# A change to a kernel

A Trainium2 kernel in raw Bass. Each change is traced through the code before it is run; then its result is given, and at the end why.

## The inputs

From the reference program:

~~~python
kernel_name = 'mk_seq_preln_d1_jaxref_r4_0b0ce3'
~~~

The reference program's inputs, by name, type and shape:

~~~text
L0_attn_x: float32 [4, 2048, 256]
L0_attn_splat_centers: float32 [16, 16, 16]
L0_attn_splat_deltas: float32 [16, 16, 16]
L0_attn_splat_log_scales: float32 [16, 16]
L0_attn_splat_log_amplitudes: float32 [16, 16]
L0_attn_movement_scale: float32 []
L0_attn_temperature: float32 []
L0_attn_qkv_w: float32 [768, 256]
L0_attn_out_w: float32 [256, 256]
L0_ffn_W_r: float32 [256, 256]
L0_ffn_W_k: float32 [256, 256]
L0_ffn_W_v: float32 [256, 256]
L0_ffn_mu_r: float32 [256]
L0_ffn_mu_k: float32 [256]
~~~

## The kernel

This version passes the check below. Parts that the changes do not touch are left out, as marked.

~~~python
from contextlib import ExitStack
import itertools
import concourse.bass as bass
from concourse import mybir
ALU = mybir.AluOpType
ACT = mybir.ActivationFunctionType
AX = mybir.AxisListType
F32 = mybir.dt.float32
F32R = mybir.dt.float32r
I32 = mybir.dt.int32
P = 128
S = 16
HEADS = 4
CHUNK = 512
NB = 4
NC = 4
KT = 16
SLICES = 8
TT = 4
HALVES = 2
STAGES = 4
UNITS = NB * STAGES * NC
TICKS = UNITS * KT
RING = 3
PROB_SLOTS = 4
# ... lines 26 to 35 left out
SHIFT_ROW = TERMS * S
ROWS = SHIFT_ROW + 1
PREP_STEPS = ("k0", "q0", "value0", "dist_k0", "dist_q0", "k1", "q1", "value1", "dist_k1", "dist_q1")
LATE_STEPS = ("k1", "q1", "dist_k1", "dist_q1")
FFN_STEPS = ("out0", "out1", "turn0", "turn1", "r0", "r1", "k0", "k1", "v0", "v1")
FFN_AFTER = {"out1": (("out0", 0),), "turn0": (("out1", 4),), "turn1": (("turn0", 0),), "r0": (("turn1", 4),), "r1": (("r0", 0),),
             "k0": (("r1", 0),), "k1": (("k0", 0),), "v0": (("k1", 2),), "v1": (("v0", 0),)}
# ... lines 43 to 57 left out
EVENT_TICKS = TICKS + 24
# ... lines 59 to 61 left out
FIRST = ("turn00", "turn01", "k0", "q0", "value00", "value01", "turn10", "turn11", "k1", "value10", "value11",
         "q1", "dist_k0", "dist_q0", "turn20", "turn21", "k2", "dist_k1", "dist_q1", "q2", "value20", "value21",
         "turn30", "turn31", "k3", "dist_k2", "dist_q2", "q3", "value30", "value31", "dist_k3", "dist_q3")
FIRST_NO = {name: n for n, name in enumerate(FIRST)}
FIRST_PARTS = 8
FIRST_EXPS = 4
# ... lines 68 to 73 stand in the diff
        for s in range(STAGES):
            if b == NB - 1 and s >= 2:
                continue
            order += [(b, s, i) for i in range(NC)]
    for i in range(NC):
        order += [(NB - 1, 2, i), (NB - 1, 3, i)]
    return order
UNIT = unit_order()
UNIT_OF = {which: u for u, which in enumerate(UNIT)}
FIRST_UNIT = {(b, s): min(UNIT_OF[b, s, i] for i in range(NC)) for b in range(NB) for s in range(STAGES)}
FINAL_UNIT = {(b, s): max(UNIT_OF[b, s, i] for i in range(NC)) for b in range(NB) for s in range(STAGES)}
def name_of(gap):
    return 3 * (gap // 2) if gap % 2 else 3 * (gap // 2) - 1
GAPS = 2 * (TICKS - 1) // 3 + 2
def max_gap(u):
    gap = 0
    while name_of(gap) < KT * (u - 1) + 4:
        gap += 2
    return gap
def steps_of(task):
    if task == LAST_BUT:
# ... lines 95 to 100 left out
def crosses_unit(gap):
    return {KT - 1: 1, 0: -1}.get((3 * (gap // 2) - 1) % KT, 0)
def rate_of(gap):
    tick = name_of(gap)
# ... lines 105 to 109 left out
def lay_side_work():
# ... lines 111 to 115 left out
    def done(task, name):
        return name not in left[task]
    def after(task, name, ticks=0):
# ... lines 119 to 140 left out
        return max(after(task, of, ticks) for of, ticks in FFN_AFTER[name])
# ... lines 142 to 155 left out
    credit, pair, spent = 0.0, 0.0, 0.0
    for gap in range(2, GAPS):
        tick = name_of(gap)
# ... lines 159 to 188 left out
PIECES_AT, SPAN, STEP_NO, PREPS, FFNS = lay_side_work()
# ... lines 190 to 195 left out
def end(task, name):
    return SPAN[task, name][1]
# ... lines 198 to 221 left out
    for tick, item in placed:
# ... lines 223 to 229 left out
def stage_tick(b, s):
    before = (b, s - 2) if s >= 2 else (b - 1, s + 2)
    tick = KT * (FINAL_UNIT[before] + 1) + 2 if before in FINAL_UNIT else KT + 4
    if b or s >= 2:
        tick = max([tick] + [split_tick(*weighed(b, s, i), 1) + 4 for i in range(NC)])
    if b:
        tick = max(tick, end(("prep", b, NC - 1), "value1") + 3)
    last = KT * FIRST_UNIT[b, s] - 12
    tick = next((t for t in range(tick, last) if not any(t <= begin(task, "out0") - 5 < t + 9 for task in FFNS)), tick)
    assert tick < KT * FIRST_UNIT[b, s] - 10, (b, s, tick)
# ... lines 240 to 245 left out
def queries_tick(u):
    b, s, i = UNIT[u]
    tick = max_tick(b, s) if u == FIRST_UNIT[b, s] else KT * (u - 1) + 1
    which = weighed(b, s, i)
    if which:
        tick = max(tick, split_tick(*which, 1) + 3)
    assert tick < KT * u - 5, (u, tick)
    return tick
LATER_STAGES = sorted([which for which in FIRST_UNIT if which != (0, 0)], key=FIRST_UNIT.get)
STAGE_NO = {which: n for n, which in enumerate(sorted(FIRST_UNIT, key=FIRST_UNIT.get))}
STAGE_AT = beside((part_tick(b, s, i), (b, s, i)) for b, s in LATER_STAGES for i in range(NC))
# ... lines 257 to 262 stand in the diff
def norm_tick(task):
    return max(begin(task, "k0") - 5, 1)
def x_tick(task):
    n = NORMED.index(task)
    return max(begin(task, "k0") - 24, norm_tick(NORMED[n - 1]) + 2 if n else 0)
# ... lines 268 to 275 left out
V_AT = beside((end(task, "value1") + 2, task) for task in NORMED)
FFN_AT = beside((begin(task, "out0") - 5, task) for task in FFNS)
FFN_LN_AT = beside((end(task, "out1") + (1, 1, 2, 3)[part], (task, part)) for task in FFNS for part in range(4))
MIX_AT = beside((later(end(task, "turn1") + (1, 1, 2, 3)[part]), (task, part)) for task in FFNS if task != LAST_BUT for part in range(4))
GATE_AT = beside((gap_of(end(task, name)), (task, name)) for task in FFNS if task != LAST_BUT for name in ("r0", "r1"))
DONE_AT = beside((end(task, "v1") + 1, task) for task in FFNS if task != LAST_BUT)
# ... lines 282 to 286 left out
    for task, name, part in PIECES_AT.get(name_of(gap), ()):
# ... lines 288 to 298 left out
def values_in(gap):
    m, odd = divmod(gap, 2)
# ... lines 301 to 306 left out
        self.before, self.steps = before, 0
# ... lines 308 to 312 left out
def preln_block(nc, x, x_columns, qkv_wT, out_wT, r_wT, k_wT, v_wT, cen_hds, del_hds, cen_hsd, del_hsd,
                log_scales, log_amps, movement, temperature, mu_r, mu_k, ident_in, headmask_in, out):
    D = x.shape[2]
    T = x.shape[1]
    assert x.shape == (NB, NC * CHUNK, HALVES * P)
    with ExitStack() as ctx:
        def sb(name, shape, dt=F32):
            return ctx.enter_context(nc.sbuf_tensor(name, shape, dt))
        def sem(name):
            return ctx.enter_context(nc.semaphore(name))
        wqkv = sb("wqkv", [P, HALVES, 3 * D])
        wout = sb("wout", [P, HALVES, D])
        wout_last = sb("wout_last", [P, 2, D])
        wr = sb("wr", [P, HALVES, D])
        wk = sb("wk", [P, HALVES, D])
        wv = sb("wv", [P, HALVES, D])
# ... lines 329 to 341 left out
        mu = sb("mu", [P, 2, HALVES])
# ... lines 343 to 350 left out
        o_raw = sb("o_raw", [P, 2, CHUNK])
        den_all = sb("den_all", [P, CHUNK])
# ... lines 353 to 363 left out
        attn = sb("attn", [P, HALVES, CHUNK])
        x_ffn = sb("x_ffn", [P, 2, TT, D])
        h_ffn = sb("h_ffn", [P, TT, D])
        h2_t = sb("h2_t", [P, HALVES, 1 + CHUNK])
        mixed_r = sb("mixed_r", [P, HALVES, CHUNK])
        mixed_k = sb("mixed_k", [P, HALVES, CHUNK])
        tmp = sb("tmp", [P, 2, CHUNK])
        k_act = sb("k_act", [P, HALVES, CHUNK])
        gate_in = sb("gate_in", [P, TT, D])
        gate = sb("gate", [P, TT, D])
# ... lines 374 to 383 left out
        ps_scores = ctx.enter_context(nc.psum_tensor("ps_scores", [P, RING, 2, CHUNK], F32))
        ps_pv = ctx.enter_context(nc.psum_tensor("ps_pv", [P, CHUNK], F32))
        ps_step = ctx.enter_context(nc.psum_tensor("ps_step", [P, CHUNK], F32))
        banks = [ps_scores[:, n // 2, n % 2, :] for n in range(6)] + [ps_pv[:, :], ps_step[:, :]]
# ... lines 388 to 398 left out
        v_kept = nc.dram_tensor("v_kept", [NB, STAGES, T, HEADS * S], F32, kind="Internal").ap()
        attn_kept = nc.dram_tensor("attn_kept", [NB, D, T], F32, kind="Internal").ap()
# ... lines 401 to 424 left out
        step_mm = sem("step_mm")
        step_free = sem("step_free")
# ... lines 427 to 440 left out
        pv_done = sem("pv_done")
        pv_free = sem("pv_free")
        den_spread = sem("den_spread")
        den_inverted = sem("den_inverted")
        scaled = sem("scaled")
        attn_stored = [sem("attn_stored_even"), sem("attn_stored_odd")]
        attn_loaded = sem("attn_loaded")
# ... lines 448 to 451 left out
        finished = sem("finished")
        out_stored = sem("out_stored")
        last_mm = sem("last_mm")
        last_copied = sem("last_copied")
# ... lines 456 to 462 stand in the diff
        max_free = sem("max_free")
        max_stored = sem("max_stored")
        MIX = 9
        MAX_TILES = KT * (HEADS * NC + 1)
        MAX_FREED = KT * (HEADS * (NC + 1) + 1)
# ... lines 468 to 470 left out
        ATTN = 16 * 4
# ... lines 472 to 485 left out
        def x_rows_of(what, b, i):
            return what[b, i * CHUNK:(i + 1) * CHUNK, :].rearrange("(n p) d -> p n d", p=P)
        last_tmp = [tmp[:, 0, :], tmp[:, 1, :], qk[:, 0, :], qk[:, 1, :]]
        block = ctx.enter_context(nc.Block())
        @block.sync
        def _(sp):
            def store_parts(b, i, half, before):
                rows = slice(half * P, (half + 1) * P)
                at = slice(i * CHUNK, (i + 1) * CHUNK)
# ... lines 495 to 501 left out
            def store_v(b, i, of, stored):
                for s in range(STAGES):
                    rows = v_kept[b, s, i * CHUNK:(i + 1) * CHUNK, :].rearrange("(n p) e -> p n e", p=P)
                    sp.dma_start(out=rows, in_=of[:, :, HEADS * S * s:HEADS * S * (s + 1)]).then_inc(stored, 16)
            def aug_rows(dram, b, s, at, e):
                half, odd = s // 2, s % 2
                rows = dram[b, half * P:(half + 1) * P, :, at]
# ... lines 509 to 513 left out
            def load_q(u, loaded):
                b, s, i = UNIT[u]
                at = slice(i * CHUNK, (i + 1) * CHUNK)
# ... lines 517 to 522 left out
            def load_v(b, s, first, count):
                odd = s % 2
                rows = v_kept[b, s, first * P:(first + count) * P, :].rearrange("(n p) e -> p n e", p=P)
                to = vals[:, odd, first:first + count, S * odd:S * odd + S, :].rearrange("p n d c -> p n (d c)")
# ... lines 527 to 531 left out
            def max_pass(b, s, u):
                sp.wait_ge(k_loaded[s % 2], LOADS_K * NC * stage_count(b, s))
                stage = STAGE_NO[b, s]
                half, odd = s // 2, s % 2
# ... lines 536 to 557 left out
            for e in range(2):
                rows = k_aug[64 * e + SHIFT_ROW:64 * e + ROWS, :, :, :].rearrange("p a b t -> p (a b t)").bitcast(F32)
# ... lines 560 to 564 left out
            for which in range(2):
                for c in range(HEADS):
                    rows = slice(32 * c + S * which, 32 * c + S * which + S)
                    sp.dma_start(out=wout_last[rows, which, :], in_=out_wT[P + rows.start:P + rows.stop, :]).then_inc(ffn_weights_loaded, 16)
            for i in range(NC + 1):
# ... lines 570 to 575 left out
                if i:
# ... lines 577 to 581 left out
                    sp.wait_ge(first_v_stored[(i - 1) % 2], 16 * STAGES * ((i + 1) // 2))
# ... lines 583 to 593 left out
            def store_attn(u):
                b, s, i = UNIT[u]
                half, odd = s // 2, s % 2
                sp.wait_ge(scaled, u + 1)
                for c in range(HEADS):
                    row = half * P + 32 * c + S * odd
                    sp.dma_start(out=attn_kept[b, row:row + S, i * CHUNK:(i + 1) * CHUNK],
                                 in_=o_raw[32 * c + S * odd:32 * c + S * odd + S, u % 2, :]).then_inc(attn_stored[u % 2], 16)
            for tick in range(EVENT_TICKS):
                for task in X_AT.get(tick, ()):
                    sp.wait_ge(prep_ln, ln_before(task))
                    b, i = task[1:]
                    at = slice(i * CHUNK, (i + 1) * CHUNK)
                    sp.dma_start(out=x_prep[:, :, :], in_=x[b, at, :].rearrange("(p n) d -> p n d", n=TT)).then_inc(x_loaded, 16)
                    if NORM_NO[task] == 1:
                        sp.wait_ge(first_mm, FIRST_NO["turn01"] + 1)
                    else:
                        before = (NORMED[NORM_NO[task] - 3], "value1") if NORM_NO[task] > 2 else (PREPS[0], "q1")
# ... lines 612 to 618 stand in the diff
                    sp.wait_ge(step_free, STEP_NO[task, "value1"] + 1)
                    store_v(*task[1:], v_rows, v_stored)
                for b, s, i in STAGE_AT.get(tick, ()):
                    before = (b, s - 2) if s >= 2 else (b - 1, s + 2)
                    sp.wait_ge(parts_stored, stored_count(b, s, NC - 1) if b or s >= 2 else PARTS * FIRST_PARTS)
                    if b:
                        sp.wait_ge(v_stored, 16 * STAGES * NC * b)
                    if before in FINAL_UNIT:
                        sp.wait_ge(scores_ready, 2 * KT * (FINAL_UNIT[before] + 1))
                        sp.wait_ge(pv_done, FINAL_UNIT[before] + 1)
                    load_k(b, s, slice(i * CHUNK, (i + 1) * CHUNK))
# ... lines 630 to 633 left out
                for u in QUERIES_AT.get(tick, ()):
                    b, s, i = UNIT[u]
                    sp.wait_ge(parts_stored, stored_count(b, s, i))
                    if u >= 2:
                        sp.wait_ge(scores_ready, 2 * KT * (u - 1))
                    load_q(u, q_loaded[u % 2])
                for task in FFN_AT.get(tick, ()):
                    n = FFN_NO[task]
                    b, i = task[1:]
                    if n >= 2:
                        sp.wait_ge(finished, n - 1)
                    sp.dma_start(out=x_ffn[:, n % 2, :, :], in_=x_rows_of(x, b, i)).then_inc(x_ffn_loaded[n % 2], 16)
                    done = max(UNIT_OF[b, s, i] for s in range(STAGES))
                    for odd in range(2):
                        sp.wait_ge(attn_stored[odd], ATTN * ((done - odd) // 2 + 1))
                    if n:
                        sp.wait_ge(step_mm, STEP_NO[FFNS[n - 1], "out1"] + 1)
                    sp.dma_start(out=attn[:, :, :], in_=attn_kept[b, :, i * CHUNK:(i + 1) * CHUNK].rearrange("(a p) t -> p a t", p=P)
                                 ).then_inc(attn_loaded, 16)
                for task in STATS_OUT_AT.get(tick, ()):
                    sp.wait_ge(prep_ln, ln_before(task) + STAT_STEPS)
                    sp.dma_start(out=norm_rows.rearrange("w (p n) -> p w n", n=TT), in_=norm[:, :, :]).then_inc(norm_stored, 16)
# ... lines 656 to 682 stand in the diff
                u, kt, pair = g // (2 * KT), g % (2 * KT) // 2, g % 2
                b, s, _ = UNIT[u]
                if g % (2 * KT) == 0:
                    pe.wait_ge(q_loaded[u % 2], LOADS_Q * (u // 2 + 1))
                    if u and u == FIRST_UNIT[b, s]:
# ... lines 688 to 690 left out
                for e in range(2):
                    rows = slice(64 * e, 64 * e + ROWS)
                    mm = pe.matmul(ps_scores[:, g % RING, e, :], k_aug[rows, s % 2, pair, kt * P:(kt + 1) * P],
                                   q_aug[rows, u % 2, pair, :], start=True, stop=True)
                mm.then_inc(scores_ready, 1)
            def values(tick, slices):
                u, kt = tick // KT, tick % KT
                b, s, _ = UNIT[u]
                at = slice(slices[0] * CHUNK // SLICES, (slices[-1] + 1) * CHUNK // SLICES)
                if slices[0] == 0:
                    pe.wait_ge(probs_ready, 2 * tick + 2)
                if kt == 0 and slices[0] == 0:
                    if u:
                        pe.wait_ge(pv_free, u)
# ... lines 705 to 709 left out
                for c in range(HEADS):
                    mm = pe.matmul(ps_pv[32 * c:32 * c + 32, at], vals[:, s % 2, kt, :, c], probs[:, tick % PROB_SLOTS, c, at],
                                   start=(kt == 0), stop=(kt == KT - 1))
                if kt == KT - 1:
                    mm.then_inc(pv_done, 1)
            def turn(src, half, bank):
                for n in range(TT):
                    mm = pe.transpose(bank[:, n * P:(n + 1) * P], src[:, n, half * P:(half + 1) * P], ident[:, :])
                return mm
            def rows_out(lhs, w, n, cols, bank):
                at = n % 2 * D
                for half in range(HALVES):
                    mm = pe.matmul(bank[:, at:at + D], lhs[:, half, n * P:(n + 1) * P], w[:, half, cols:cols + D],
                                   start=(half == 0), stop=(half == HALVES - 1))
                return mm
# ... lines 725 to 730 left out
            def quarters(out, lhs, rhs, start, stop):
                for c in range(4):
                    mm = pe.matmul(out[32 * c:32 * c + 32, :], lhs[:, 32 * c:32 * c + 32], rhs, start=start, stop=stop)
# ... lines 734 to 736 left out
            def rows_in_quarters(lhs, w, pair, first, last, cols):
                n, half, at = columns_of(first, last)
                rows = (2 * pair + n) * P
                return quarters(ps_step[:, n * D + at.start:n * D + at.stop], lhs[:, half, rows:rows + P],
                                w[:, half, cols + at.start:cols + at.stop], first == 0, last == 7)
            def columns_in_quarters(w, cols, rhs, first, last):
                n, half, at = columns_of(first, last)
                at = slice(n * D + at.start, n * D + at.stop)
                return quarters(ps_step[:, at], w[:, half, cols:cols + P], rhs[:, half, at], first == 0, last == 7)
            def distances_in_quarters(side, index, first, last):
                at = slice(first * P, (last + 1) * P)
                for c in range(4):
                    mm = pe.matmul(ps_step[32 * c:32 * c + 32, at], packed_w[:, index, 32 * c:32 * c + 32],
                                   packed[:, side, c // 2, at], start=True, stop=True)
                return mm
            def prep_piece(task, name, first, last):
# ... lines 753 to 756 left out
                index = int(name[-1])
                if kind == "prep" and name == "k0" and first == 0:
                    pe.wait_ge(prep_ln, ln_before(task) + NORM_STEPS)
                if name.startswith("value"):
                    mm = rows_in_quarters(src, wqkv, index, first, last, 2 * D)
                elif name.startswith("dist"):
# ... lines 763 to 767 left out
                    mm = distances_in_quarters(side, index, first, last)
                else:
                    cols = (0 if name[0] == "q" else D) + index * P
                    mm = columns_in_quarters(wqkv, cols, src, first, last)
                if last == pieces_of(name) - 1:
                    mm.then_inc(step_mm, 1)
            def ffn_product(name, part, bank):
                index = int(name[-1])
# ... lines 776 to 784 left out
            def ffn_piece(task, name, first, last):
# ... lines 786 to 800 left out
                index = int(name[-1])
                if name.startswith("turn"):
                    mm = turn(h_ffn, index, ps_step[:, :])
                elif name.startswith("out"):
                    mm = rows_in_quarters(attn, wout, index, first, last, 0)
                elif name.startswith("r"):
                    mm = rows_in_quarters(mixed_r, wr, index, first, last, 0)
                elif name.startswith("k"):
                    mm = columns_in_quarters(wk, index * P, mixed_k, first, last)
                else:
                    mm = rows_in_quarters(k_act, wv, index, first, last, 0)
                if last == pieces_of(name) - 1:
                    mm.then_inc(step_mm, 1)
            def max_pass(b, s, u, gap):
# ... lines 815 to 818 left out
                with pe.Fori(0, KT) as qt:
                    pe.wait_ge(max_free, MAX_FREED * stage + (HEADS * (NC + 1) + 1) * qt + 1)
                    pe.wait_ge(max_q_loaded, 32 * (KT * stage + qt + 1) + again)
                    for c in range(HEADS):
                        rows = slice(64 * (c % 2), 64 * (c % 2) + SHIFT_ROW)
# ... lines 824 to 852 left out
            def first_project(which, i):
# ... lines 854 to 856 left out
                for half in range(HALVES):
                    mm = columns_out(wqkv, D if which == "k" else 0, first_t[i][:, half, :], half, bank)
                mm.then_inc(first_mm, 1)
            def first_values(i):
                for pair in range(2):
                    bank = first_bank(f"value{i}{pair}")
                    for n in range(2):
                        mm = rows_out(first_t[i], wqkv, 2 * pair + n, 2 * D, bank)
# ... lines 865 to 885 left out
            for half in range(HALVES):
                mm = pe.matmul(ps_setup[0:1, half * P:(half + 1) * P], bound[:, half:half + 1], ident[:, :],
# ... lines 888 to 914 left out
            for gap in range(GAPS):
# ... lines 916 to 918 left out
                for g in range(3 * gap, min(3 * gap + 3, 2 * TICKS)):
# ... lines 920 to 934 left out
            n = FFN_NO[LAST]
            def closing(name, bank):
                for part in range(1 if name.startswith("turn") else 2):
                    mm = ffn_product(name, part, banks[bank])
                mm.then_inc(last_mm, 1)
# ... lines 940 to 949 stand in the diff
                    mm = pe.matmul(banks[t][:, 0:D], o_raw[:, (UNITS - 1) % 2, t * P:(t + 1) * P], wout_last[:, 1, :],
# ... lines 951 to 964 stand in the diff
            closing("turn1", 5)
            pe.wait_ge(last_evicted, 2)
# ... lines 967 to 983 stand in the diff
                           (params[:, 0:1], movement.broadcast_to([P, 1])), (inv_var[:, :], log_scales),
                           (cen_t[:, :, :], cen_hds.rearrange("(a p) s -> p a s", p=P)),
                           (del_t[:, :, :], del_hds.rearrange("(a p) s -> p a s", p=P)),
                           (cen_n[:, :, :], cen_hsd.rearrange("(a p) s -> p a s", p=P)),
                           (del_n[:, :, :], del_hsd.rearrange("(a p) s -> p a s", p=P)),
                           (mu[:, 0, :], mu_r), (mu[:, 1, :], mu_k)):
                act.dma_start(out=to, in_=of).then_inc(consts_loaded, 16)
# ... lines 991 to 995 left out
            def copy(name, to, func=ACT.Copy):
                bank = banks[FIRST_NO[name] % 8]
                act.wait_ge(first_mm, FIRST_NO[name] + 1)
                act.activation(to, bank if len(to.shape) == 2 else bank.rearrange("p (n d) -> p n d", d=D), func).then_inc(first_copied, 1)
# ... lines 1000 to 1008 left out
            def first_values(i):
                if i >= 2:
                    act.wait_ge(first_v_stored[i % 2], 16 * STAGES * (i // 2))
                for pair in range(2):
                    copy(f"value{i}{pair}", first_v[i % 2][:, 2 * pair:2 * pair + 2, :])
            def first_weights(i):
                act.wait_ge(first_summed, 2 * (i + 1))
                act.activation(weight[:, :, :], weight[:, :, :], ACT.Exp, scale=inv_var[:, 0:1]).then_inc(weighted, 1)
# ... lines 1017 to 1041 left out
            for gap in range(GAPS):
                for g in range(3 * gap, min(3 * gap + 3, 2 * TICKS)):
                    exponentials(g)
                for task, name in GATE_AT.get(gap, ()):
                    two = slice(2 * int(name[1]), 2 * int(name[1]) + 2)
                    act.wait_ge(step_mm, STEP_NO[task, name] + 1)
                    act.activation(gate[:, two, :], ps_step[:, :].rearrange("p (n d) -> p n d", d=D), ACT.Tanh, scale=0.5).then_inc(step_free, 1)
                for task, half, side in WEIGH_AT.get(gap, ()):
                    act.wait_ge(step_free, STEP_NO[task, f"dist_{'kq'[side]}{half}"] + 1)
                    act.activation(weight[:, side, :], weight[:, side, :], ACT.Exp, scale=inv_var[:, half:half + 1]).then_inc(weighted, 1)
            def last_turned(first):
                for half in range(HALVES):
                    act.wait_ge(last_mm, first + half)
                    act.activation(h2_t[:, half, 1:1 + CHUNK], banks[4 + half], ACT.Copy).then_inc(last_copied, 1)
            def last_old(which):
# ... lines 1057 to 1066 stand in the diff
            before = FFNS[FFN_NO[LAST_BUT] - 1]
            act.wait_ge(last_mixed, 1)
            last_turned(1)
# ... lines 1070 to 1089 stand in the diff
            for pair, bank in ((0, 4), (1, 5)):
                act.wait_ge(last_mm, 15 + pair)
                last_gate(pair, bank)
        @block.gpsimd
        def _(pool):
            pool.memset(wout_last[:, :, :], 0.0).then_inc(zeros_set, 1)
            pool.wait_ge(zeros_set, 1)
            for odd in range(2):
                pool.memset(vals[:, odd, :, S * (1 - odd):S * (2 - odd), :], 1.0).then_inc(zeros_set, 1)
                pool.wait_ge(zeros_set, odd + 2)
            pool.memset(packed_w[:, :, :], 0.0).then_inc(packed_set, 1)
            for tick in range(TICKS):
                for task, name in EVICT_AT.get(tick, ()):
                    if (task, name) in SQUARE_NO:
                        side = int(name[0] == "q")
                        pool.wait_ge(step_free, STEP_NO[task, name] + 1)
# ... lines 1106 to 1109 left out
                        for c in range(4):
                            b, a = divmod(c, 2)
                            of = qk[32 * c:32 * c + 32, side, :]
                            pool.tensor_tensor(packed[64 * a + 32:64 * a + 64, side, b, :], of, of, ALU.mult).then_inc(squared, 1)
                            pool.wait_ge(squared, 4 * SQUARE_NO[task, name] + c + 1)
                    if task[0] == "ffn" and name in ("k0", "k1"):
                        half = int(name[1])
# ... lines 1117 to 1129 stand in the diff
        def _(v):
            def newton(ln_v, ln_y, ln_a, steps_sem, n, rounds):
                for _ in range(rounds):
                    v.wait_ge(steps_sem, n.total())
                    v.tensor_tensor(ln_a, ln_y, ln_y, ALU.mult).then_inc(steps_sem, n.step())
                    v.wait_ge(steps_sem, n.total())
                    v.scalar_tensor_tensor(out=ln_a, in0=ln_a, scalar=-0.5, in1=ln_v, op0=ALU.mult, op1=ALU.mult).then_inc(steps_sem, n.step())
                    v.wait_ge(steps_sem, n.total())
                    v.scalar_tensor_tensor(out=ln_y, in0=ln_a, scalar=1.5, in1=ln_y, op0=ALU.add, op1=ALU.mult).then_inc(steps_sem, n.step())
            def rsqrt_seed(moments, ln_v, ln_y, ln_a, steps_sem, n):
                v.wait_ge(steps_sem, n.total())
                v.tensor_scalar(ln_v, moments[:, :, 1], LN_EPS, None, ALU.add).then_inc(steps_sem, n.step())
# ... lines 1142 to 1144 left out
                v.tensor_scalar(ln_y.bitcast(I32), ln_a.bitcast(I32), -1.0, float(RSQRT_SEED), ALU.mult, ALU.add
                                ).then_inc(steps_sem, n.step())
            def layernorm(kind, nth, xin, h, steps_sem, part):
                stats, moments, ln_v, ln_y, ln_a = ln_tiles[kind]
                base = LN_STEPS * nth
# ... lines 1150 to 1199 left out
            def first_layernorms(chunks, loaded, steps_sem):
                tiles = [(i, t) for i in chunks for t in range(TT)]
                at = slice(TT * (chunks[0] - 1), TT * (chunks[-1] - 1) + TT)
# ... lines 1203 to 1239 left out
            def sum_squares(dst, bank, half):
                return v.tensor_scalar(dst, bank, cen_sq[:, half:half + 1], 0.0, ALU.add, ALU.max)
            def first_sum(name, slot):
                v.wait_ge(first_mm, FIRST_NO[name] + 1)
                sum_squares(weight[:, slot, :], banks[FIRST_NO[name] % 8], 0).then_inc(first_summed, 1)
            def evict_prep(task, name):
                v.wait_ge(step_mm, STEP_NO[task, name] + 1)
                bank = ps_step[:, :]
                index = int(name[-1])
                if name.startswith("value"):
                    if index == 0:
                        if NORM_NO[task] == 1:
                            v.wait_ge(first_v_stored[0], 16 * STAGES * NC // 2)
                        else:
                            v.wait_ge(v_stored, 16 * STAGES * (NORM_NO[task] - 1))
                    v.tensor_copy(v_rows[:, 2 * index:2 * index + 2, :], bank.rearrange("p (n d) -> p n d", d=D)).then_inc(step_free, 1)
                elif name.startswith("dist"):
                    side = int(name[5] == "q")
                    if name[5] == "k":
                        v.wait_ge(split_steps, 2 * PARTS_BEFORE[task, index])
                    sum_squares(weight[:, side, :], bank, index).then_inc(step_free, 1)
                else:
                    v.tensor_copy(qk[:, int(name[0] == "q"), :], bank).then_inc(step_free, 1)
            def relu(half, bank):
                return v.tensor_scalar(k_act[:, half, :], bank, 0.0, None, ALU.max)
            def relu_squared(half, bank, nth):
# ... lines 1266 to 1274 stand in the diff
                                              op0=ALU.mult, op1=ALU.add)
            def evict_ffn(task, name):
                n = FFN_NO[task]
                if name == "out0":
                    v.wait_ge(x_ffn_loaded[n % 2], 16 * (n // 2 + 1))
                v.wait_ge(step_mm, STEP_NO[task, name] + 1)
                index = int(name[-1])
                bank = ps_step[:, :]
                if name.startswith("out"):
                    rows = x_ffn[:, n % 2, 2 * index:2 * index + 2, :]
                    v.tensor_tensor(rows, bank.rearrange("p (n d) -> p n d", d=D), rows, ALU.add).then_inc(step_free, 1)
                elif name.startswith("turn"):
                    if index == 0:
                        v.wait_ge(mix_steps, MIX * n)
                        carry(task).then_inc(mix_steps, 1)
                        v.wait_ge(mix_steps, MIX * n + 1)
                    v.tensor_copy(h2_t[:, index, 1:1 + CHUNK], bank).then_inc(step_free, 1)
                elif name.startswith("k"):
                    relu(index, bank).then_inc(step_free, 1)
                elif name.startswith("v"):
# ... lines 1295 to 1301 stand in the diff
                return v.tensor_copy(h2_t[:, :, 0:1], h2_t[:, :, CHUNK:CHUNK + 1])
            def mixed(part, old):
                which, half = divmod(part, 2)
                return v.scalar_tensor_tensor(out=(mixed_r, mixed_k)[which][:, half, :], in0=h2_t[:, half, 1:1 + CHUNK],
                                              scalar=mu[:, which, half:half + 1], in1=old, op0=ALU.mult, op1=ALU.add)
            def mix(task, part):
                n = Count(MIX * FFN_NO[task] + 1 + 2 * part)
                which, half = divmod(part, 2)
                v.wait_ge(step_free, STEP_NO[task, "turn1"] + 1)
                v.wait_ge(mix_steps, n.total())
                v.tensor_scalar(tmp[:, part % 2, :], h2_t[:, half, 0:CHUNK], one_minus_mu[:, which, half:half + 1], None,
                                ALU.mult).then_inc(mix_steps, n.step())
                v.wait_ge(mix_steps, n.total())
                mixed(part, tmp[:, part % 2, :]).then_inc(mix_steps, n.step())
            def take(u):
                v.wait_ge(pv_done, u + 1)
                if u >= 2:
                    v.wait_ge(attn_stored[u % 2], ATTN * (u // 2))
                v.tensor_copy(o_raw[:, u % 2, :], ps_pv[:, :]).then_inc(pv_free, 1)
            def spread(u):
                v.wait_ge(pv_free, u + 1)
                if u:
                    v.wait_ge(scaled, u)
                v.transpose(den_all[:, :], o_raw[:, u % 2, :]).then_inc(den_spread, 1)
            def invert(u):
                one = 0 if UNIT[u][1] % 2 else S
                v.wait_ge(den_spread, u + 1)
                v.reciprocal(den_columns[:, :], den_all[:, one:CHUNK:32]).then_inc(den_inverted, 1)
            def replicate(u, at):
                blocks = slice(at.start // 32, at.stop // 32)
                columns = den_columns[:, blocks].unsqueeze(2).broadcast_to([P, blocks.stop - blocks.start, 32])
                return v.transpose(den_all[:, at].rearrange("p (n t) -> p n t", t=32), columns)
# ... lines 1334 to 1393 left out
            for half in range(HALVES):
                v.tensor_scalar(shift[:, half, :], bound[:, half:half + 1].broadcast_to([P, CHUNK]), -1.0, None,
                                ALU.mult).then_inc(setup_dve, n.step())
# ... lines 1397 to 1402 left out
            assert n.steps == SETUP_STEPS, n.steps
# ... lines 1404 to 1412 left out
            for half in range(HALVES):
                for c in range(4):
                    heads, a = slice(32 * c, 32 * c + 32), c % 2
# ... lines 1416 to 1420 left out
            for tick in range(EVENT_TICKS):
                for stage in MAX_AT.get(tick, ()):
                    with v.If(unsafe == 1):
                        max_pass(*stage, FIRST_UNIT[stage])
                for task, name in EVICT_AT.get(tick, ()):
                    if task[0] != "ffn":
# ... lines 1427 to 1433 stand in the diff
                for u in LEAVE_AT.get(tick - 1, ()):
                    invert(u)
                    v.wait_ge(den_inverted, INVERT_STEPS * u + 1)
                    replicate(u, slice(0, CHUNK)).then_inc(den_inverted, 1)
                for u in LEAVE_AT.get(tick - LEFT_TICKS + 1, ()):
                    v.wait_ge(den_inverted, INVERT_STEPS * (u + 1))
                    v.tensor_tensor(o_raw[:, u % 2, :], o_raw[:, u % 2, :], den_all[:, :], ALU.mult).then_inc(scaled, 1)
                for task, part in MIX_AT.get(tick, ()):
                    mix(task, part)
                for task in DONE_AT.get(tick, ()):
                    n = FFN_NO[task]
                    v.wait_ge(step_free, STEP_NO[task, "v1"] + 1)
                    finish(n, slice(0, TT)).then_inc(finished, 1)
# ... lines 1447 to 1450 left out
                for task, part in FFN_LN_AT.get(tick, ()):
                    n = FFN_NO[task]
                    if part == 0:
                        v.wait_ge(step_free, STEP_NO[task, "out1"] + 1)
                    layernorm("ffn", n, x_ffn[:, n % 2, :, :], h_ffn, ffn_ln, part)
                for task, half, side in SPLIT_AT.get(tick, ()):
                    late_split(task, half, side)
            n = FFN_NO[LAST]
            v.wait_ge(mix_steps, MIX * (n - 1))
# ... lines 1460 to 1473 stand in the diff
                rows = x_ffn[:, n % 2, 2 * pair:2 * pair + 2, :]
                v.tensor_tensor(rows, ps_scores[:, pair, :, 0:D], rows, ALU.add).then_inc(last_evicted, 1)
# ... lines 1476 to 1504 stand in the diff
SETUP_SHIFT = 22
SETUP_STEPS = 24
def kernel(L0_attn_x, L0_attn_splat_centers, L0_attn_splat_deltas, L0_attn_splat_log_scales,
           L0_attn_splat_log_amplitudes, L0_attn_movement_scale, L0_attn_temperature, L0_attn_qkv_w,
# ... lines 1509 to 1521 left out
    def by_stage(w):
        v = np.asarray(w)[2 * heads * hd:].reshape(HALVES, HEADS, 2, hd, -1)
# ... lines 1524 to 1553 left out
~~~

## The check

Each version is built for the chip and then run in the instruction-level simulator with its race detector on. The run must end, and the outputs must be finite and agree with the reference within bounds. A version can fail by a data race, a semaphore race, a deadlock, NaN or inf, wrong values, a read of memory that it has not written, or a refusal by the build. The simulator fills memory that was never written with NaN and refuses most reads of bytes that still belong to an earlier tile.

## Change 1, to the kernel above

~~~diff
--- before.py
+++ after.py
@@ -68,6 +68,7 @@
 WARM = 22
 LAST_BUT = ("ffn", NB - 1, NC - 2)
 LAST = ("ffn", NB - 1, NC - 1)
+LAST_ROWS = (slice(0, 2), slice(2, 3), slice(3, 4))
 def unit_order():
     order = []
     for b in range(NB):
@@ -257,6 +258,7 @@
 MAX_AT = beside((max_tick(b, s), (b, s)) for b, s in LATER_STAGES)
 QUERIES_AT = beside((queries_tick(u), u) for u in range(1, UNITS))
 LEAVE_AT = beside((KT * (u + 1) + 1, u) for u in range(UNITS - 1))
+LAST_ATTN_AT = end(LAST_BUT, "out1") + 1
 EVICT_AT = beside((last, which) for which, (first, last) in SPAN.items())
 def later(tick):
     return tick + 1 if tick % KT == KT - 2 else tick
@@ -456,7 +458,6 @@
         last_mixed = sem("last_mixed")
         last_evicted = sem("last_evicted")
         last_relu = sem("last_relu")
-        last_added = sem("last_added")
         last_squared = sem("last_squared")
         max_q_loaded = sem("max_q_loaded")
         max_mm = sem("max_mm")
@@ -612,7 +613,8 @@
                         sp.wait_ge(step_mm, STEP_NO[before] + 1)
                     sp.dma_start(out=normed_t[NORM_NO[task] % 2], in_=x_columns[b, :, at].rearrange("(a p) t -> p a t", p=P)).then_inc(columns_loaded, 16)
                 for u in LEAVE_AT.get(tick - LEFT_TICKS, ()):
-                    store_attn(u)
+                    if UNIT[u] != (LAST[1], STAGES - 2, LAST[2]):
+                        store_attn(u)
                 for task, half in PARTS_AT.get(tick, ()):
                     store_parts(task[1], task[2], half, PARTS_BEFORE[task, half])
                 for task in V_AT.get(tick, ()):
@@ -656,27 +658,26 @@
                 for task in STATS_IN_AT.get(tick, ()):
                     sp.wait_ge(norm_stored, 16 * NORM_NO[task])
                     sp.dma_start(out=spread_norm, in_=norm_rows.unsqueeze(0).broadcast_to([P, 2, CHUNK])).then_inc(norm_loaded, 16)
+                if tick == LAST_ATTN_AT:
+                    for odd in range(2):
+                        done = UNIT_OF[LAST[1], odd, LAST[2]]
+                        sp.wait_ge(attn_stored[done % 2], ATTN * (done // 2 + 1))
+                    sp.wait_ge(step_mm, STEP_NO[LAST_BUT, "out1"] + 1)
+                    sp.dma_start(out=attn[:, 0, :], in_=attn_kept[LAST[1], 0:P, LAST[2] * CHUNK:(LAST[2] + 1) * CHUNK]
+                                 ).then_inc(attn_loaded, 16)
                 for task in DONE_AT.get(tick - 1, ()):
                     sp.wait_ge(finished, FFN_NO[task] + 1)
                     sp.dma_start(out=x_rows_of(out, *task[1:]), in_=gate_in[:, :, :]).then_inc(out_stored, 16)
             n = FFN_NO[LAST]
             b, i = LAST[1:]
-            at = slice(i * CHUNK, (i + 1) * CHUNK)
             sp.wait_ge(finished, n - 1)
             sp.dma_start(out=x_ffn[:, n % 2, :, :], in_=x_rows_of(x, b, i)).then_inc(x_ffn_loaded[n % 2], 16)
-            for odd in range(2):
-                sp.wait_ge(attn_stored[odd], ATTN * ((UNITS - 2 - odd) // 2 + 1))
-            sp.wait_ge(step_mm, STEP_NO[LAST_BUT, "out1"] + 1)
-            sp.dma_start(out=attn[:, 0, :], in_=attn_kept[b, 0:P, at]).then_inc(attn_loaded, 16)
-            for c in range(HEADS):
-                sp.dma_start(out=attn[32 * c:32 * c + S, 1, :], in_=attn_kept[b, P + 32 * c:P + 32 * c + S, at]).then_inc(attn_loaded, 16)
             sp.wait_ge(finished, n)
             sp.dma_start(out=x_rows_of(out, *LAST_BUT[1:]), in_=gate_in[:, :, :]).then_inc(out_stored, 16)
-            for pair in range(2):
-                sp.wait_ge(finished, n + pair + 1)
-                two = slice(2 * pair, 2 * pair + 2)
-                sp.dma_start(out=x_rows_of(out, b, i)[:, two, :], in_=gate_in[:, two, :]).then_inc(out_stored, 16)
-            sp.wait_ge(out_stored, 16 * (n + 2))
+            for part, rows in enumerate(LAST_ROWS):
+                sp.wait_ge(finished, n + part + 1)
+                sp.dma_start(out=x_rows_of(out, b, i)[:, rows, :], in_=gate_in[:, rows, :]).then_inc(out_stored, 16)
+            sp.wait_ge(out_stored, 16 * (n + len(LAST_ROWS)))
         @block.tensor
         def _(pe):
             def scores(g):
@@ -940,10 +941,13 @@
             pe.wait_ge(ffn_ln, LN_STEPS * n)
             closing("turn0", 4)
             closing("turn1", 5)
-            pe.wait_ge(attn_loaded, 16 * n + 16 * (1 + HEADS))
+            assert UNIT[UNITS - 2:] == [(LAST[1], STAGES - 2, LAST[2]), (LAST[1], STAGES - 1, LAST[2])]
+            pe.wait_ge(attn_loaded, 16 * (n + 1))
+            pe.wait_ge(scaled, UNITS - 1)
             for t in range(TT):
-                pe.matmul(banks[t][:, 0:D], attn[:, 0, t * P:(t + 1) * P], wout[:, 0, :], start=True, stop=False)
-                pe.matmul(banks[t][:, 0:D], attn[:, 1, t * P:(t + 1) * P], wout_last[:, 0, :], start=False, stop=False)
+                at = slice(t * P, (t + 1) * P)
+                pe.matmul(banks[t][:, 0:D], attn[:, 0, at], wout[:, 0, :], start=True, stop=False)
+                pe.matmul(banks[t][:, 0:D], o_raw[:, (UNITS - 2) % 2, at], wout_last[:, 0, :], start=False, stop=False)
             for pair in range(2):
                 pe.wait_ge(scaled, UNITS + pair)
                 for t in (2 * pair, 2 * pair + 1):
@@ -951,14 +955,13 @@
                                    start=False, stop=True)
                 mm.then_inc(last_mm, 1)
             pe.wait_ge(step_free, SIDE_STEPS)
-            pe.wait_ge(pv_free, UNITS)
-            pe.wait_ge(last_added, 2)
-            closing("r0", 7)
-            closing("r1", 6)
+            pe.wait_ge(last_mixed, 3)
+            closing("k0", 7)
+            closing("k1", 6)
             pe.wait_ge(last_evicted, 1)
-            pe.wait_ge(last_added, 4)
-            closing("k0", 0)
-            closing("k1", 1)
+            pe.wait_ge(last_mixed, 5)
+            closing("r0", 0)
+            closing("r1", 1)
             pe.wait_ge(last_copied, 2)
             pe.wait_ge(ffn_ln, LN_STEPS * (n + 1))
             closing("turn0", 4)
@@ -967,17 +970,20 @@
             pe.wait_ge(last_squared, 2)
             closing("v0", 2)
             closing("v1", 3)
-            pe.wait_ge(last_copied, 12)
-            pe.wait_ge(last_mixed, 4)
+            pe.wait_ge(last_copied, 8)
+            pe.wait_ge(last_mixed, 8)
             closing("k0", 7)
             closing("k1", 6)
-            pe.wait_ge(last_copied, 16)
-            pe.wait_ge(last_mixed, 6)
+            pe.wait_ge(last_copied, 12)
+            pe.wait_ge(last_mixed, 10)
             closing("r0", 4)
             closing("r1", 5)
+            pe.wait_ge(last_copied, 10)
             pe.wait_ge(last_evicted, 6)
-            closing("v0", 0)
-            closing("v1", 1)
+            for part, rows in enumerate(LAST_ROWS):
+                for t in range(rows.start, rows.stop):
+                    mm = rows_out(k_act, wv, t, 0, banks[part])
+                mm.then_inc(last_mm, 1)
         @block.scalar
         def _(act):
             for to, of in ((headmask[:, :], headmask_in), (amp[:, :], log_amps), (params[:, 1:2], temperature.broadcast_to([P, 1])),
@@ -1057,10 +1063,6 @@
                 for half in range(HALVES):
                     act.activation(last_tmp[2 * which + half], h2_t[:, half, 0:CHUNK], ACT.Copy,
                                    scale=one_minus_mu[:, which, half:half + 1]).then_inc(last_copied, 1)
-            def last_new(which, to):
-                for half in range(HALVES):
-                    act.activation(to[:, half, :], h2_t[:, half, 1:1 + CHUNK], ACT.Copy,
-                                   scale=mu[:, which, half:half + 1]).then_inc(last_copied, 1)
             def last_gate(pair, bank):
                 act.activation(gate[:, 2 * pair:2 * pair + 2, :], banks[bank].rearrange("p (n d) -> p n d", d=D), ACT.Tanh,
                                scale=0.5).then_inc(last_copied, 1)
@@ -1070,20 +1072,17 @@
             act.wait_ge(last_copied, 2)
             act.wait_ge(mix_steps, MIX * FFN_NO[LAST_BUT])
             act.wait_ge(step_mm, max(STEP_NO[before, name] for name in ("k1", "v1")) + 1)
+            last_old(1)
             last_old(0)
-            last_new(0, mixed_r)
-            last_old(1)
-            last_new(1, mixed_k)
-            for pair, bank in ((0, 7), (1, 6)):
-                act.wait_ge(last_mm, 5 + pair)
-                last_gate(pair, bank)
-            for half in range(HALVES):
-                act.wait_ge(last_mm, 7 + half)
-                act.activation(k_act[:, half, :], banks[half], ACT.Relu).then_inc(last_copied, 1)
-            act.wait_ge(last_mixed, 2)
+            for half, bank in ((0, 7), (1, 6)):
+                act.wait_ge(last_mm, 5 + half)
+                act.activation(k_act[:, half, :], banks[bank], ACT.Relu).then_inc(last_copied, 1)
+            for pair in range(2):
+                act.wait_ge(last_mm, 7 + pair)
+                last_gate(pair, pair)
+            act.wait_ge(last_mixed, 6)
             last_turned(9)
-            act.wait_ge(last_copied, 16)
-            act.wait_ge(last_added, 4)
+            act.wait_ge(last_copied, 12)
             last_old(1)
             last_old(0)
             act.wait_ge(last_evicted, 4)
@@ -1117,13 +1116,8 @@
                         pool.wait_ge(step_free, STEP_NO[task, name] + 1)
                         pool.tensor_tensor(k_act[:, half, :], k_act[:, half, :], k_act[:, half, :], ALU.mult).then_inc(k_squared, 1)
                         pool.wait_ge(k_squared, 2 * FFN_NO[task] + half + 1)
-            for which, to in ((0, mixed_r), (1, mixed_k)):
-                for half in range(HALVES):
-                    pool.wait_ge(last_copied, 5 + 4 * which + half)
-                    pool.tensor_tensor(to[:, half, :], to[:, half, :], last_tmp[2 * which + half], ALU.add).then_inc(last_added, 1)
-                    pool.wait_ge(last_added, 2 * which + half + 1)
             for half in range(HALVES):
-                pool.wait_ge(last_copied, 13 + half)
+                pool.wait_ge(last_copied, 7 + half)
                 pool.tensor_tensor(k_act[:, half, :], k_act[:, half, :], k_act[:, half, :], ALU.mult).then_inc(last_squared, 1)
                 pool.wait_ge(last_squared, half + 1)
         @block.vector
@@ -1266,9 +1260,8 @@
                 relu(half, bank).then_inc(last_relu, 1)
                 v.wait_ge(last_relu, nth)
                 return v.tensor_tensor(k_act[:, half, :], k_act[:, half, :], k_act[:, half, :], ALU.mult)
-            def gated(pair, bank):
-                two = slice(2 * pair, 2 * pair + 2)
-                return v.scalar_tensor_tensor(out=gate_in[:, two, :], in0=gate[:, two, :], scalar=1.0,
+            def gated(rows, bank):
+                return v.scalar_tensor_tensor(out=gate_in[:, rows, :], in0=gate[:, rows, :], scalar=1.0,
                                               in1=bank.rearrange("p (n d) -> p n d", d=D), op0=ALU.add, op1=ALU.mult)
             def finish(n, two):
                 return v.scalar_tensor_tensor(out=gate_in[:, two, :], in0=gate_in[:, two, :], scalar=0.5, in1=x_ffn[:, n % 2, two, :],
@@ -1295,7 +1288,7 @@
                     v.wait_ge(step_free, STEP_NO[task, "r1"] + 1)
                     if n and index == 0:
                         v.wait_ge(out_stored, 16 * n)
-                    gated(index, bank).then_inc(step_free, 1)
+                    gated(slice(2 * index, 2 * index + 2), bank).then_inc(step_free, 1)
             def carry(task):
                 if task[2] == 0:
                     return v.memset(h2_t[:, :, 0:1], 0.0)
@@ -1427,7 +1420,7 @@
                         evict_prep(task, name)
                     elif name not in ("r0", "r1"):
                         evict_ffn(task, name)
-                if tick < TICKS and tick % KT == KT - 1:
+                if tick < TICKS - 1 and tick % KT == KT - 1:
                     take(tick // KT)
                 for u in LEAVE_AT.get(tick, ()):
                     spread(u)
@@ -1460,14 +1453,21 @@
             carry(LAST_BUT).then_inc(last_mixed, 1)
             u = UNITS - 1
             last_o = o_raw[:, u % 2, :]
-            spread(u)
+            v.wait_ge(pv_done, UNITS)
+            v.wait_ge(scaled, u)
+            v.transpose(den_all[:, :], ps_pv[:, :]).then_inc(den_spread, 1)
             invert(u)
             v.wait_ge(den_inverted, INVERT_STEPS * u + 1)
             for pair in range(2):
+                replicate(u, slice(pair * CHUNK // 2, (pair + 1) * CHUNK // 2)).then_inc(den_inverted, 1)
+            v.wait_ge(attn_stored[u % 2], ATTN * (u // 2))
+            for pair in range(2):
                 at = slice(pair * CHUNK // 2, (pair + 1) * CHUNK // 2)
-                replicate(u, at).then_inc(den_inverted, 1)
                 v.wait_ge(den_inverted, INVERT_STEPS * u + 2 + pair)
-                v.tensor_tensor(last_o[:, at], last_o[:, at], den_all[:, at], ALU.mult).then_inc(scaled, 1)
+                v.tensor_tensor(last_o[:, at], ps_pv[:, at], den_all[:, at], ALU.mult).then_inc(scaled, 1)
+            for nth, part in enumerate((2, 3, 0, 1)):
+                v.wait_ge(last_copied, 3 + nth)
+                mixed(part, last_tmp[part]).then_inc(last_mixed, 1)
             v.wait_ge(x_ffn_loaded[n % 2], 16 * (n // 2 + 1))
             for pair in range(2):
                 v.wait_ge(last_mm, 3 + pair)
@@ -1476,29 +1476,30 @@
             v.wait_ge(last_evicted, 2)
             for part in range(4):
                 layernorm("ffn", n, x_ffn[:, n % 2, :, :], h_ffn, ffn_ln, part)
-            v.wait_ge(last_copied, 10)
+            v.wait_ge(last_mixed, 5)
             carry(LAST).then_inc(last_mixed, 1)
             v.wait_ge(last_mm, 8)
             for nth, part in enumerate((2, 3, 0, 1)):
-                v.wait_ge(last_copied, 17 + nth)
+                v.wait_ge(last_copied, 13 + nth)
                 mixed(part, last_tmp[part]).then_inc(last_mixed, 1)
-            v.wait_ge(last_copied, 12)
+            v.wait_ge(last_copied, 10)
             v.wait_ge(out_stored, 16 * (n - 1))
             for pair, bank in ((0, 2), (1, 3)):
                 v.wait_ge(last_mm, 11 + pair)
-                gated(pair, banks[bank]).then_inc(last_evicted, 1)
+                gated(slice(2 * pair, 2 * pair + 2), banks[bank]).then_inc(last_evicted, 1)
             v.wait_ge(last_evicted, 4)
             finish(n - 1, slice(0, TT)).then_inc(finished, 1)
             for half, bank in ((0, 7), (1, 6)):
                 v.wait_ge(last_mm, 13 + half)
                 relu_squared(half, banks[bank], half + 1).then_inc(last_evicted, 1)
             v.wait_ge(out_stored, 16 * n)
-            for pair, bank in ((0, 0), (1, 1)):
-                v.wait_ge(last_copied, 21 + pair)
-                v.wait_ge(last_mm, 17 + pair)
-                gated(pair, banks[bank]).then_inc(last_evicted, 1)
-                v.wait_ge(last_evicted, 7 + pair)
-                finish(n, slice(2 * pair, 2 * pair + 2)).then_inc(finished, 1)
+            for part, rows in enumerate(LAST_ROWS):
+                v.wait_ge(last_copied, 17 + rows.start // 2)
+                v.wait_ge(last_mm, 17 + part)
+                cols = slice(rows.start % 2 * D, rows.start % 2 * D + (rows.stop - rows.start) * D)
+                gated(rows, banks[part][:, cols]).then_inc(last_evicted, 1)
+                v.wait_ge(last_evicted, 7 + part)
+                finish(n, rows).then_inc(finished, 1)
 N_CONSTS = 11
 SETUP_AMP = 10
 SETUP_BOUND = 17
~~~

### Trace

1. Hunks in order. Constants: UNITS = 64, TICKS = 1024, ATTN = 64, CHUNK = 512, D = 256. The closing code treats LAST as the last FFN, so n = 15.
- `LAST_ROWS`: three row groups, (0,2), (2,3), (3,4).
- `LAST_ATTN_AT`: a tick after `end(LAST_BUT, "out1")`.
- Semaphore `last_added` removed.
- SP: `store_attn` skipped for unit (3,2,3), u = 62; `attn_stored[0]` loses 64.
- SP: load of `attn[:, 0, :]` moved into the tick loop; loads of `attn[:, 1]` removed; three output stores, final `out_stored` wait.
- PE: `o_raw[:, 0]` replaces `attn[:, 1]`; new `scaled` and `attn_loaded` waits.
- PE: k before r in banks 7, 6, then 0, 1; `pv_free >= UNITS` wait removed; `last_mixed` waits.
- PE: renumbered waits; final v products in banks 0, 1, 2.
- ACT: `last_new` removed; relu and gate reordered; `last_copied` renumbered.
- POOL: adds removed; squares wait on `last_copied` 7, 8.
- DVE: `gated` takes rows; `take(63)` dropped; last unit read straight from `ps_pv`; four `mixed` added; final loop over `LAST_ROWS`.

2. `attn_stored`. Batch 3 order: (3,0,i) = 48..51, (3,1,i) = 52..55, then 56..63 alternate stages 2 and 3, so the new assert holds with 62 = (3,2,3), 63 = (3,3,3). Even stores are now u = 0..60, 31 × 64 = 1984; odd stores u = 1..61, 31 × 64 = 1984.
- `take(62)` waits even >= 64 × 31 = 1984: reachable.
- `FFN_AT` for LAST_BUT has done = 61: even waits 64 × 31, odd 64 × 31. Both are met without unit 62.
- The new DVE wait `attn_stored[1] >= ATTN * 31` is the store of unit 61, which frees `o_raw[:, 1]` before `last_o` is written.

3. The moved load. Half 0 of chunk 3 is written by units 51 and 55, both odd. The waits are `attn_stored[1] >= 64 × 26 = 1664` and `64 × 28 = 1792`. Could 1792 be reached by a mix of increments from units 55 and 57? `take(57)` waits `attn_stored[1] >= 64 × 28` before `scaled` lets store 57 be issued, so 1792 is a full count. SP has also already waited 1984 at `FFN_AT` for LAST_BUT, five ticks before that task's out0. The overwrite of `attn[:, 0]` is held by `step_mm >= STEP_NO[LAST_BUT, "out1"] + 1`. `attn_loaded`: 15 loads give 240, this one 256 = 16 × (n + 1), matching PE. The tick lies inside the loop, since out1 ends before TICKS.

4. PE read of `o_raw[:, 0]`. It is guarded by `scaled >= 63`, the scaling of unit 62. Rows 32c..32c+15 hold attention; the other rows hold denominator × reciprocal, finite, and meet rows of `wout_last[:, 0]` that the memset left zero. Nothing writes slot 0 after unit 62.

5. Last unit from PSUM. `pv_done` increments on `kt == KT - 1`; the new wait is `pv_done >= UNITS`, the same count that `take(63)` used (u + 1 = 64). `scaled >= 63` frees `den_all`, as in `spread`. `v.transpose` with a PSUM source is new: the Trainium skill's "PSUM — Partial Sum Buffer" lets VectorE read any dtype from PSUM, one tensor input per instruction. The transpose has one input, and the multiply has one PSUM input (`ps_pv`) and one SBUF input. The DMA page lists the DVE transpose only as SBUF to SBUF, so a builder check on this operand is an open risk. Both `replicate` calls write disjoint halves of `den_all` after `invert` finished; each multiply waits for its own count, base + 2 and base + 3. `scaled` ends at 64 and 65.

6. Bank 6 is `ps_pv`. With `pv_free >= UNITS` gone, can `closing("k1", 6)` overwrite it under DVE's reads? PE waits `scaled >= UNITS + pair`, up to 65, earlier in its stream. That is the completion of the last `ps_pv` read. Bank 7 is held by `step_free >= SIDE_STEPS`.

7. Counts.
- `last_mm`: turn 1-2, out 3-4, k 5-6, r 7-8, turn 9-10, v 11-12, k 13-14, r 15-16, final v 17-19.
- `last_copied`: turned 1-2, old(1) 3-4, old(0) 5-6, relu 7-8, gate 9-10, turned 11-12, old(1) 13-14, old(0) 15-16, gate 17-18.
- `last_mixed`: carry 1, parts 2, 3, 0, 1 give 2-5, carry 6, parts give 7-10.
- `last_evicted`: 1-2 out, 3-4 gated, 5-6 relu_squared, 7-9 final.

old(1) writes `last_tmp[2]`, `[3]`, read by parts 2, 3 after 3, 4; old(0) feeds parts 0, 1 after 5, 6. PE k waits 3 and 8, r waits 5 and 10. All match.

8. First mix round. Overwriting `mixed_r`, `mixed_k` and `tmp` needs the previous task's readers done: ACT waits `mix_steps` and `step_mm` of `before` k1/v1 ahead of count 3, which DVE waits on. `carry(LAST)` writes `h2_t` column 0: ACT's reads (3-6) precede the mixed ops, and `last_mixed >= 5` covers them. `last_turned(9)` waits `last_mixed >= 6`, so all `h2_t` reads are finished; that also frees `last_tmp` for 13-16. The second mix waits `last_mm >= 8`, the end of the r reads.

9. Banks in the tail.
- r0 into bank 0 and r1 into bank 1 need only `last_evicted >= 1`: pair 0 reads `ps_scores[:, 0, :, 0:D]`, banks 0 and 1, so that count frees both.
- v into banks 2, 3 follows `last_evicted >= 2`.
- Second k into 7, 6 waits `last_copied >= 8` (relu reads). r into 4, 5 waits 12.
- Final v into 0, 1 waits `last_copied >= 10`. Bank 2 was read by gated count 3, covered by `last_evicted >= 6`.
- While DVE reads bank `part`, PE writes only later banks.

10. `k_act` and `gate`. ACT relu writes 7, 8; POOL squares after them; PE v waits `last_squared >= 2`. `relu_squared` follows `last_mm >= 13`, which comes after the v reads since matmuls complete in program order. Gates 9-10 are read after `last_copied >= 10`; gates 17-18 wait `last_evicted >= 4`.

11. Final rows. `rows_out` writes at `n % 2 * D`: t = 0, 1 to bank 0 columns 0 and 256; t = 2 to bank 1 column 0; t = 3 to bank 2 column 256. `cols` gives 0:512, 0:256, 256:512, the same places. Gate waits are 17, 18, 18. `finished` reaches 15 at LAST_BUT, then 16-18, matching SP. `out_stored` totals (14 + 1 + 3) × 16 = 288 = 16 × (15 + 3).

12. Deadlock? DVE's first mixes need ACT 3-6, which need `last_mm` 1-2 and carry 1, all earlier. PE's k needs those mixes; DVE's eviction needs `last_mm` 3-4, issued before k. `ffn_ln` precedes turn 9, and carry 6 precedes ACT 11. No cycle forms.

13. Weighing. No fault follows from the printed lines. The riskiest new access is DVE reading `ps_pv` after the `pv_free` wait was dropped, closed by PE's `pe.wait_ge(scaled, UNITS + pair)`. The residual risk is a refusal of the PSUM-source transpose. The forecast is a pass.

Verdict before the run: it passes the check (chance of passing: 77 in 100).

### Result

The version passed the check. It also gave the right result on a Trainium2 chip.

## Why change 1 passed

A near version failed with a data race:

~~~text
PsumBankConflict: PSUM bank conflict (core 0): DVE READ(ps_scores) and the earlier PE WRITE(ps_scores) both use PSUM bank 1, partitions 0-31, and nothing orders them: the earlier instruction is PE instruction #13673 and engine DVE is only synchronized with PE instructions through #13671.
Prior Instruction I-22823 :  PE Matmult out=[dt.float32@ps_scores_set+768:[[3072, 128], [1, 256]]] in=[dt.float32@wv_set+256:[[512, 128], [1, 256]], dt.float32@k_act_set+896:[[1024, 128], [1, 128]]] start_tensor_calc=False stop_tensor_calc=True tile_size=(128, 128) tile_position=(0, 0)  update:S[last_mm]++1
[cut]
~~~

From that version to this one:

~~~diff
--- before.py
+++ after.py
@@ -981,7 +981,7 @@
             pe.wait_ge(last_copied, 10)
             pe.wait_ge(last_evicted, 6)
-            for rows in LAST_ROWS:
+            for part, rows in enumerate(LAST_ROWS):
                 for t in range(rows.start, rows.stop):
-                    mm = rows_out(k_act, wv, t, 0, banks[t // 2])
+                    mm = rows_out(k_act, wv, t, 0, banks[part])
                 mm.then_inc(last_mm, 1)
         @block.scalar
@@ -1498,5 +1498,5 @@
                 v.wait_ge(last_mm, 17 + part)
                 cols = slice(rows.start % 2 * D, rows.start % 2 * D + (rows.stop - rows.start) * D)
-                gated(rows, banks[rows.start // 2][:, cols]).then_inc(last_evicted, 1)
+                gated(rows, banks[part][:, cols]).then_inc(last_evicted, 1)
                 v.wait_ge(last_evicted, 7 + part)
                 finish(n, rows).then_inc(finished, 1)
~~~

The tightest place is the new `LAST_ROWS` split of the final v product. Rows 2 and 3 are released to DVE separately, at `last_mm` 18 and 19, so DVE reads row 2's product while PE may still be writing row 3's.

`rows_out` places a row at `at = n % 2 * D`. In the near version `banks[t // 2]` put t = 2 in bank 1, columns 0:256, and t = 3 in bank 1, columns 256:512. The message names that write: I-22823 goes to `ps_scores_set+768` (512 + 256), takes `k_act_set+896` (512 + 3 × 128) and increments `last_mm`. The DVE read is cut from the message. It is likely `gated` for part 1, which waits `last_mm >= 17 + part` = 18 and so is synchronized only through #13671, two PE instructions before #13673.

The rule is in the Trainium skill's "PSUM — Partial Sum Buffer": two engines on one bank × quadrant collide even at disjoint columns. The message agrees with it. `banks[part]` moves row 3 to bank 2, so each DVE read uses a bank PE has finished. Bank 2's earlier reader, `gated` at `last_evicted` 3, is covered by `pe.wait_ge(last_evicted, 6)`. The near version on a chip: not run.

The trace in hindsight. Step 9 decided it: "While DVE reads bank `part`, PE writes only later banks", with step 11 matching `cols` to banks 0, 1, 2. Step 13 ranked the `ps_pv` read as riskiest; the near version's run shows the final bank choice was a place that could break. The build and the correct chip result settle step 5's doubt: `v.transpose` accepts this PSUM source. Some steps leaned on left-out lines: n = 15 in step 1 (`FFN_NO`), the claim in step 3 that out1 ends before TICKS (`SPAN`), and the order of `pv_done` increments in step 5 (`values_in`). The pass bears these out.

To carry over. When a matmul result is split into parts that another engine reads one at a time while PE may still be writing the next, check that each part has its own PSUM bank (or quadrant): a wait on part k does not cover the PE's write of part k + 1, and disjoint columns of one bank × quadrant still collide.
